# A change to a kernel

A Trainium2 kernel in raw Bass. Each change is traced through the code before it is run; then its result is given, and at the end why.

## The inputs

From the reference program:

~~~python
kernel_name = 'mk_early_fusion_d2_tok_img768_r4_3024fa'
~~~

The reference program's inputs, by name, type and shape:

~~~text
x: float32 [16, 3, 128, 128]
txt: float32 [16, 32, 192]
L0_tok_ln_weight: float32 [3840]
L0_tok_ln_bias: float32 [3840]
L0_tok_proj_weight: float32 [192, 3840]
L0_tok_proj_bias: float32 [192]
L0_attn_W_reduce: float32 [192, 96]
L0_attn_b_reduce: float32 [96]
L0_attn_W_qkv: float32 [96, 288]
L0_attn_b_qkv: float32 [288]
L0_attn_W_proj: float32 [96, 192]
L0_attn_b_proj: float32 [192]
L0_ffn_w_router: float32 [192, 8]
L0_ffn_wi: float32 [8, 192, 768]
L0_ffn_wo: float32 [8, 768, 192]
L1_attn_w_qkv: float32 [576, 192]
L1_attn_w_proj: float32 [192, 192]
L1_attn_b_proj: float32 [192]
L1_ffn_slot_params: float32 [192, 8, 4]
L1_ffn_scale: float32 []
L1_ffn_W_down: float32 [8, 192, 24]
L1_ffn_b_down: float32 [8, 24]
L1_ffn_W_up: float32 [8, 24, 192]
L1_ffn_b_up: float32 [8, 192]
~~~

## The kernel

This version passes the check below. Parts that the changes do not touch are left out, as marked.

~~~python
from contextlib import ExitStack
import concourse.bass as bass
from concourse import mybir
ALU = mybir.AluOpType
ACT = mybir.ActivationFunctionType
F32 = mybir.dt.float32
AX_X = mybir.AxisListType.X
AX_XY = mybir.AxisListType.XY
B, C, IMG, PATCH = 16, 3, 128, 16
SIDE = IMG // PATCH
IMG_TOK = SIDE * SIDE
TXT_TOK = 32
# ... lines 13 to 23 left out
J, NB, QB = 4, 3, 32
TOK = NB * 128
TILES = J * NB
# ... lines 27 to 32 left out
S = 2 * N
# ... lines 34 to 68 left out
def build(nc, xin, xhalo, txt, wtok, wtok2, lnw, lnb, tokbias, consts, wred, bred, wqkv0, bqkv0, wproj0, bproj0,
          wrouter, wi, wo, wq1, wkv1, wproj1, bproj1, slots, lscale, wdown, bdown, wup, bup, out):
    with ExitStack() as ctx:
        def sb(name, shape, dt=F32):
            return ctx.enter_context(nc.sbuf_tensor("sb_" + name, shape, dt))
        sems = {}
        def sem(name):
            if name not in sems:
                sems[name] = ctx.enter_context(nc.semaphore(name))
            return sems[name]
        def need(eng, name, count):
            if count > 0:
                eng.wait_ge(sem(name), count)
# ... lines 82 to 88 left out
        h = sb("h", [128, J, NB, D])
# ... lines 90 to 92 left out
        p_var = sb("p_var", [128, 8 + 3 * NB * J + 2 * PS_])
# ... lines 94 to 115 left out
        stat6 = sb("stat6", [128, NB, 6])
        mv_a = sb("mv_a", [128, J, NB, 2])
        rs_a = sb("rs_a", [128, J, NB])
        sd_a = sb("sd_a", [128, J, NB])
        mv_r = sb("mv_r", [128, J, NB, 2])
        dm_r = sb("dm_r", [128, NB])
        rs_r = sb("rs_r", [128, J, NB])
        xn = sb("xn", [128, NB, D])
        xnT = sb("xnT", [HD, 2, TOK])
        xrT = sb("xrT", [C1 + 1, TOK + 8])
        qT = sb("qT", [C1, TOK + 8])
        smax = sb("smax", [128, NGRP, 4 * GRP])
        ssum = sb("ssum", [128, NGRP, 4 * GRP])
        oT = sb("oT", [WP, 3, TOK])
        mid = sb("attn0_hidT_attn1", [128, 9216])
        k_exp = mid[0:C1, 0:1536].rearrange("c (r t) -> c r t", r=GRP)
        v_exp = mid[:, 1536:4608].rearrange("k (q b s c) -> k q b s c", q=2, b=4, s=SEGS)
        prob = mid[:, 4608:7680].rearrange("t (q g b r k) -> t q g b r k", q=2, g=NGRP, b=4, r=GRP)
        probT = mid[:, 7680:9216].rearrange("k (g b t) -> k g b t", g=NGRP, b=4)
        w_router = sb("w_router", [HD, 2, E])
        xn2 = sb("xn2", [128, J, NB, D])
        logits = sb("logits", [128, J + 1, NB, E])
        choice = sb("choice", [128, J, 5, 2 * E])
        r_exp = sb("r_exp", [128, TILES, E])
        r_sums = sb("r_sums", [128, 2, TILES])
        r_sum = sb("r_first_sum", [128, J, E])
        r_top = sb("r_top", [128, 3, NB])
        r_e = sb("r_e", [128, 2, NB, E])
        slot_of = sb("slot_of", [128, TILES, E])
        gate_of = sb("gate_of", [128, TILES, E])
        turn_space = sb("onehot_combT", [128, TILES * E // 2 * 128])
        onehot = turn_space[:, 0:2 * NB * E * CAP].rearrange("t (q b s) -> t q b s", q=2, b=NB)
        x_sq = turn_space[:, 0:4 * nx].rearrange("k (q t n) -> k q t n", q=4, t=KT)
        x_ss = turn_space[:, 4 * nx:4 * nx + 512].rearrange("k (q n) -> k q n", q=2)
        w_pT = turn_space[0:HD, 5 * nx:5 * nx + 2 * WP].rearrange("k (a c) -> k a c", a=2)
        combT = turn_space[:].rearrange("s (i e t) -> s i e t", i=TILES, e=E // 2)
        comb = sb("comb", [128, 2, E, PADCAP])
        ne = E * PAIRS * CAP
        xeT = x_space[:, 0:2 * ne].rearrange("k (a e g c) -> k a e g c", a=2, e=E, g=PAIRS)
        wi_sl = sb("wi_sl", [128, NW, WI_COLS])
        wo_sl = sb("wo_sl", [128, NW, FT, D])
        hidT = mid[:, 0:2 * FT * SLOTS].rearrange("f (q t s) -> f q t s", q=2, t=FT)
        e_out = w_space[:].rearrange("s (g e) d -> s g e d", g=PAIRS)
        w_q1 = sb("w_q1", [HD, 2, D])
        w_kv1 = sb("w_kv1", [HD, 2, 2 * D])
        w_proj1 = sb("w_proj1", [HD + 1, 2, D])
        kv1 = mid[:, 0:1152].rearrange("t (b n) -> t b n", b=NB)
        abs_k = mid[:, 1152:1152 + D]
        q1T = mid[0:HD, 1728:2496].rearrange("k (a t) -> k a t", a=2)
# ... lines 165 to 172 stand in the diff
        slot_s = sb("slot_s", [HD, 6, 2 * PS_])
        l_scale = sb("l_scale", [HD, 1])
        w_down = sb("w_down", [HD, 2, D])
        b_down = sb("b_down", [HD, 2])
        w_up = sb("w_up", [HD, 2, D])
        b_up = sb("b_up", [128, D])
        mv_s = sb("mv_s", [128, NB, 2])
        soft_st = sb("soft_stat", [128, 10, NB])
        xs = mid[:, 4032:4608].rearrange("t (b d) -> t b d", b=NB)
        xsT = mid[0:HD, 4608:5376].rearrange("k (a t) -> k a t", a=2)
        dspT = mid[:, 5376:5472]
        dsp = mid[:, 5472:5568].rearrange("t (b s) -> t b s", b=NB)
        dsp_bd = mid[:, 5568:5952].rearrange("t (b q s) -> t b q s", b=NB, q=4)
        cmb = mid[:, 5952:6048].rearrange("t (b s) -> t b s", b=NB)
        cmbT = mid[:, 6048:6144].rearrange("s (b t) -> s b t", b=NB)
        y_t = mid[:, 6144:6912].rearrange("s (j d) -> s j d", j=J)
        x_tT = x_space[0:HD, 0:1024].rearrange("k (a s) -> k a s", a=2)
        hidS = x_space[0:HD, 1024:2048].rearrange("k (a s) -> k a s", a=2)
        cmb_bd = x_space[:, 2048:2048 + TILES * 128].rearrange("s (j b q t) -> s j b q t", j=J, b=NB, q=4)
        c_st = sb("c_st", [128, 3, NB])
        d_st = sb("d_st", [128, 3])
        def flip(dst, src):
            rows = src.shape[0]
            return nc.tensor.transpose(dst, src, ident[0:rows, 0:rows])
        def flat(x):
            return x.rearrange("p (b t) -> p b t", b=4)
        def comb_bank(j, part):
            return ((3, 2) if j == 0 else (5, 6))[part]
        def store(eng, j, b):
            eng.dma_start(out[4 * j + b].rearrange("(k t) d -> t k d", k=NB), h[QB * b:QB * b + QB, j]
                          ).then_inc(sem("stored"), 16)
        block = ctx.enter_context(nc.Block())
        @block.sync
        def _(sp):
            def load_images(n):
                q = n % NX
                if n >= NX:
                    sp.wait_ge(sem("tok_ps"), (n - NX) // 2 + 1)
                sp.dma_start(x_k[:, q, 0:KT - 1], xin[n]).then_inc(sem(f"x_in{q}"), 16)
                sp.dma_start(x_k[0:HALO2, q, KT - 1], xhalo[n]).then_inc(sem(f"x_in{q}"), 16)
            def load_expert(e):
# ... lines 214 to 239 left out
            sp.dma_start(h[:, :, 2], txt.rearrange("(j b) t d -> (b t) j d", j=J)).then_inc(sem("txt_in"), 16)
# ... lines 241 to 243 left out
            for dst, src in [(w_red[:, :, 0:C1], wred), (w_red[:, :, C1:], wrouter), (b_red[:], bred), (w_qkv0[0:C1], wqkv0),
# ... lines 245 to 247 left out
                sp.dma_start(dst, src).then_inc(sem("attn0_in"), 16)
# ... lines 249 to 253 left out
            for dst, src in [(w_q1[:], wq1), (w_kv1[:], wkv1), (w_proj1[0:HD], wproj1),
# ... lines 255 to 257 left out
                sp.dma_start(dst, src).then_inc(sem("layer1_in"), 16)
# ... lines 259 to 262 left out
            for j in range(J):
# ... lines 264 to 268 left out
        def _(gp):
            def add_power(dst, var, rows, width, eps, n):
                own = p_var[0:rows, at[0]:at[0] + width]
                at[0] += width
                gp.tensor_scalar(own, var, eps, None, ALU.add).then_inc(sem("p_var"), 1)
                gp.wait_ge(sem("p_var"), n)
                return gp.tensor_tensor(dst, own, half[0:rows, 0:width], ALU.pow)
            at = [0]
            sets = [0]
            def then(ins):
                sets[0] += 1
                ins.then_inc(sem("setup"), 1)
                gp.wait_ge(sem("setup"), sets[0])
            then(gp.memset(prob[:], 0.0))
            then(gp.memset(half[:], -0.5))
            then(gp.memset(sel[:], 0.0))
            for c in range(4):
                then(gp.memset(sel[32 * c:32 * c + 1], 1.0))
            then(gp.memset(x_k[HALO2:128, :, KT - 1], 0.0))
            gp.sem_inc(sem("x_pad"), 1)
            then(gp.memset(xrT[:], 0.0))
            then(gp.memset(qT[:], 0.0))
            then(gp.memset(qmask[:], 0.0))
            then(gp.memset(masks[:], 0.0))
            then(gp.memset(xrT[C1:C1 + 1], 1.0))
            then(gp.memset(oT[C1:WP], 1.0))
            then(gp.memset(comb[:], 0.0))
            then(gp.memset(w_space[:, W_TILES:], 0.0))
            for b in range(4):
                then(gp.memset(qmask[QB * b:QB * b + QB, b:b + 1], 1.0))
            for a in (0, 64):
                then(gp.memset(masks[a:a + QB, 1, a:a + 64], 1.0))
                then(gp.memset(masks[a + QB:a + 64, 1, a + QB:a + 64], 1.0))
                then(gp.memset(masks[a:a + QB, 2, a + QB:a + 64], 1.0))
                then(gp.memset(masks[a:a + 64, 3, a:a + 64], 1.0))
            gp.wait_ge(sem("cst_in"), 16)
            gp.tensor_copy(w_eff[:, :, D], const("mult")).then_inc(sem("mult_ready"), 1)
            for a in (0, 64):
                then(gp.tensor_copy(masks[a:a + 64, 0, a:a + 64], const("tri", 64)[:, 0:64]))
            gp.sem_inc(sem("pads_zero"), 1)
            calls = [0]
            def token_scale(n):
                calls[0] += 1
                gp.wait_ge(sem("tok_var"), n + 1)
                add_power(tok_stat[:, n % 2, 4:5], tok_stat[:, n % 2, 3:4], 128, 1, LN_EPS, calls[0]
                          ).then_inc(sem("tok_rs"), 1)
            def norm_scale(name, j, dst, mv):
# ... lines 316 to 337 stand in the diff
            gp.wait_ge(sem("eo_ps"), 2 * E)
            gp.memset(o1T[HD:HD + 1, 0], 1.0).then_inc(sem("pads_zero"), 1)
            gp.wait_ge(sem("pads_zero"), 2)
            def soft_scale(j):
                gp.wait_ge(sem("s_var"), 2 * j + 2)
# ... lines 343 to 349 stand in the diff
        def _(pe):
            def free(**counts):
                for name, count in counts.items():
                    pe.wait_ge(sem(name), count)
            def patch_tile(j, blk, t):
                bank, at = TOK_AT[j][blk]
                rows = 128 if t < KT - 1 else HALO2
                for b in range(4):
                    cols = slice(IMG_TOK * (b % 2) + QB * blk, IMG_TOK * (b % 2) + QB * blk + QB)
                    nc.tensor.matmul(PS[QB * b:QB * b + QB, bank, at:at + D + 1], x_k[0:rows, (2 * j + b // 2) % NX, t, cols],
                                     w_eff[0:rows, t], start=(t == 0), stop=(t == KT - 1))
            def weight_sums():
                pe.wait_ge(sem("lnwb_in"), 32)
                for t in range(KT):
                    for k in range(5 * t, min(5 * t + 5, W_TILES)):
                        if k in W_CHUNKS:
                            pe.wait_ge(sem(f"wtok_in{W_CHUNKS.index(k)}"), 16)
                        if k < WIDE_TILES:
                            nc.tensor.matmul(PS[:, 0, 0:D], ln_b[:, k:k + 1].to_broadcast([128, 128]), w_tok[:, k],
                                             start=(k == 0), stop=False)
                        else:
                            m = k - WIDE_TILES
                            c = m % 4 * 32
                            nc.tensor.matmul(PS[c:c + 32, 2, 0:D], ln_b[:, k:k + 1].to_broadcast([128, 32]), w_tok[:, k],
                                             start=(m < 4), stop=(m > W_TILES - WIDE_TILES - 4))
                    if t == KT - 1:
                        pe.wait_ge(sem("wtok2_in"), 16)
                        nc.tensor.matmul(PS[0:32, 2, 0:D], ln_b[0:HALO2, W_TILES:W_TILES + 1].to_broadcast([HALO2, 32]),
                                         w_tok2[:], start=False, stop=True)
                    if t == 0:
                        pe.wait_ge(sem("cst_in"), 16)
                    pe.wait_ge(sem("w_eff"), t + 1)
                    rows, c = (128 if t < KT - 1 else HALO2), t % 4 * 32
                    mm = nc.tensor.matmul(PS[c:c + 32, 1, 0:D], ones[0:rows, 0:32], w_eff[0:rows, t, 0:D],
                                          start=(t < 4), stop=(t >= 4))
                    if t == KT - 1:
                        mm.then_inc(sem("sums_ps"), 1)
                    if t == 3:
                        pe.wait_ge(sem("x_in0"), 32)
                        pe.wait_ge(sem("x_in1"), 32)
                        pe.wait_ge(sem("mult_ready"), 1)
                    for u in FIRST_TILES.get(t, ()):
# ... lines 392 to 433 left out
            def turn_inputs(j):
                if j == 0:
                    pe.wait_ge(sem("bias_row"), 2)
                for blk in range(NB):
                    pe.wait_ge(sem("a_xn"), NB * j + blk + 1)
                    for kh in range(2):
                        dst = flat(PS[0:HD, kh, 0:TOK])[:, :, blk * QB:(blk + 1) * QB]
                        mm = flip(dst, xn[:, blk, kh * HD:(kh + 1) * HD])
                mm.then_inc(sem("a_xnT_ps"), 1)
# ... lines 443 to 501 left out
            def count_choices(j):
                pe.wait_ge(sem("r_choice"), 2 * j + 2)
                dst = PS[:, 4, TOK:TOK + NB * 2 * E].rearrange("t (b e) -> t b e", b=NB)
                nc.tensor.matmul(dst, masks[:, 0], choice[:, j, 0:5:2], start=True, stop=False, skip_group_check=True)
                nc.tensor.matmul(dst[:, 1:3], masks[:, 1], choice[:, j, 0:2], start=False, stop=False, skip_group_check=True)
                nc.tensor.matmul(dst[:, 0:2], masks[:, 2], choice[:, j, 3:5], start=False, stop=False, skip_group_check=True)
                nc.tensor.matmul(dst[:, :, E:], masks[:, 3], r_sum[:, j].unsqueeze(1).to_broadcast([128, NB, E]),
                                 start=False, stop=True, skip_group_check=True).then_inc(sem("r_count_ps"), 1)
            def dispatch(j):
                use = DISP_USE[j]
                banks = DISP_BANKS[use % 3]
                for blk in range(NB):
                    pe.wait_ge(sem("r_xn"), NB * j + blk + 1)
                    pe.wait_ge(sem("onehot"), NB * j + blk + 1)
                    for hf in range(2):
                        rows = slice(64 * hf, 64 * hf + 64)
                        mm = nc.tensor.matmul(PS[:, banks[hf], 0:E * CAP], xn2[rows, j, blk, 0:128], onehot[rows, j % 2, blk],
                                              start=(blk == 0), stop=(blk == NB - 1), skip_group_check=True)
                mm.then_inc(sem("disp_ps"), 1)
            def dispatch_tails(p):
                use = TAIL_USE[p]
                banks = DISP_BANKS[use % 3]
                for blk in range(NB):
                    for z in range(2):
                        if blk == 0:
                            pe.wait_ge(sem("r_xn"), NB * (2 * p + z) + NB)
                            pe.wait_ge(sem("onehot"), NB * (2 * p + z) + NB)
                        for hf in range(2):
                            rows = slice(64 * hf, 64 * hf + 64)
                            mm = nc.tensor.matmul(PS[z * DT:(z + 1) * DT, banks[hf], 0:E * CAP], xn2[rows, 2 * p + z, blk, 128:D],
# ... lines 532 to 591 left out
            def turn_linear(j):
                need(pe, "b_q1T", j)
                for blk in range(NB):
                    pe.wait_ge(sem("b_xn"), NB * j + blk + 1)
                    for kh in range(2):
                        mm = flip(PS[0:HD, kh, blk * 128:(blk + 1) * 128], xn[:, blk, kh * HD:(kh + 1) * HD])
                mm.then_inc(sem("b_xnT_ps"), 1)
# ... lines 599 to 642 left out
            def linear_outputs(j):
# ... lines 644 to 647 left out
                for mh in range(2):
                    for b in range(4):
                        dst = PS[0:HD, 1 + mh, 0:TOK].rearrange("k (x b t) -> k b x t", x=NB, b=4)[:, b]
                        src = q1T[:, mh].rearrange("k (x b t) -> k b x t", x=NB, b=4)[:, b]
                        mm = nc.tensor.matmul(dst, kv_bd[:, b, mh], src, start=True, stop=True)
# ... lines 653 to 666 left out
            def turn_soft(j):
                pe.wait_ge(sem("moe_h"), 2 * J)
# ... lines 669 to 695 left out
            def soft_hidden(a, b):
                pe.wait_ge(sem("s_xtT"), b)
                if a == 0:
                    pe.wait_ge(sem("b_q1T"), J)
                    pe.wait_ge(sem("b_o1T"), J)
# ... lines 701 to 707 left out
            def slot_outputs(j):
                pe.wait_ge(sem("s_hidm"), 4 if j == J - 1 else 2)
                if j == 0:
                    pe.wait_ge(sem("b_h"), 2 * J)
                if j == 1:
                    pe.wait_ge(sem("s_xtT"), J)
# ... lines 714 to 718 left out
            def token_outputs(j):
                pe.wait_ge(sem("s_yt"), j + 1)
                pe.wait_ge(sem("s_cmbbd"), j + 1)
                if j == 0:
                    pe.wait_ge(sem("s_lgT"), J)
                    pe.wait_ge(sem("s_dexp"), J)
# ... lines 725 to 962 left out
        def _(act):
# ... lines 964 to 980 left out
            def keep_inputs(j):
                act.wait_ge(sem("a_xnT_ps"), j + 1)
# ... lines 983 to 998 left out
            def keep_keys(j):
# ... lines 1000 to 1002 left out
                for r in range(GRP):
                    nc.scalar.activation(k_exp[:, r], PS[0:C1, 0, 0:TOK], ACT.Copy, scale=hm[:, r:r + 1]
# ... lines 1005 to 1011 left out
            def exp_scores(j, g):
                act.wait_ge(sem("a_sub"), NGRP * j + g + 1)
                pr = prob[:, j % 2, g].rearrange("t b r k -> t (b r) k")[:, :, 0:SEG]
                nc.scalar.activation(pr, pr, ACT.Exp, scale=SCALE0).then_inc(sem("a_exp"), 1)
# ... lines 1016 to 1051 left out
            def keep_linear_inputs(j):
                act.wait_ge(sem("b_xnT_ps"), j + 1)
# ... lines 1054 to 1232 left out
            for j in range(J):
# ... lines 1234 to 1237 left out
        def _(ve):
            def fold_weights():
# ... lines 1240 to 1243 left out
                for t in range(KT - 1):
                    shifts = range(5 * t, 5 * t + 5) if t < KT_IN else range(5 * t, 5 * t + 1)
                    for k in shifts:
                        if k > 0 and k in W_CHUNKS:
                            ve.wait_ge(sem(f"wtok_in{W_CHUNKS.index(k)}"), 16)
                        dst = w_eff[:, t, 0:D]
                        if k == shifts[0]:
                            ins = ve.tensor_scalar(dst, w_tok[:, k], ln_w[:, k:k + 1], None, ALU.mult)
                        else:
                            ve.wait_ge(sem("fold"), n)
                            ins = ve.scalar_tensor_tensor(dst, w_tok[:, k], ln_w[:, k:k + 1], dst, ALU.mult, ALU.add)
# ... lines 1255 to 1260 left out
                ve.tensor_scalar(w_eff[0:HALO2, KT - 1, 0:D], w_tok2[:], ln_w[0:HALO2, W_TILES:W_TILES + 1], None,
                                 ALU.mult).then_inc(sem("w_eff"), 1)
            def keep_sums():
                ve.wait_ge(sem("spread_ps"), 1)
                ve.wait_ge(sem("tokbias_in"), 16)
                ve.tensor_tensor(bias_row[:], PS[:, 0, 0:D], tok_bias[:], ALU.add).then_inc(sem("bias_row"), 1)
                ve.tensor_copy(col_sum[:], PS[:, 0, D:2 * D]).then_inc(sem("bias_row"), 1)
                ve.wait_ge(sem("bias_row"), 2)
            def token_rows(n):
                bank, at = TOK_AT[n // 2][n % 2]
                ps, st = PS[:, bank, at:at + D + 1], tok_stat[:, n % 2]
                sq = PS[:, bank, SQ_AT + n % 2:SQ_AT + n % 2 + 1]
                ve.wait_ge(sem("tok_ps"), n // 2 + 1)
                ve.tensor_scalar(st[:, 0:1], ps[:, D:D + 1], -1.0 / PATCH_DIM, None, ALU.mult).then_inc(sem("tok_m"), 1)
                ve.wait_ge(sem("tok_m"), 2 * n + 1)
                ve.tensor_tensor(st[:, 2:3], st[:, 0:1], st[:, 0:1], ALU.mult).then_inc(sem("tok_m"), 1)
                ve.scalar_tensor_tensor(tok_mid[:, n % 2], col_sum[:], st[:, 0:1], ps[:, 0:D], ALU.mult, ALU.add
                                        ).then_inc(sem("tok_mid"), 1)
                ve.wait_ge(sem("tok_m"), 2 * n + 2)
                ve.scalar_tensor_tensor(st[:, 3:4], sq, 1.0 / PATCH_DIM, st[:, 2:3], ALU.mult, ALU.subtract
                                        ).then_inc(sem("tok_var"), 1)
            def token_write(n):
                ve.wait_ge(sem("tok_rs"), n + 1)
                ve.wait_ge(sem("tok_mid"), n + 1)
                ve.scalar_tensor_tensor(h[:, n // 2, n % 2], tok_mid[:, n % 2], tok_stat[:, n % 2, 4:5], bias_row[:],
                                        ALU.mult, ALU.add).then_inc(sem("h_tok"), 1)
            stats = [0]
            def moments(name, j, mv):
                for blk in range(NB):
                    ve.bn_stats(stat6[:, blk], h[:, j, blk]).then_inc(sem("stat6"), 1)
                for blk in range(NB):
                    stats[0] += 1
                    ve.wait_ge(sem("stat6"), stats[0])
                    ve.bn_aggr(mv[:, blk], stat6[:, blk]).then_inc(sem(name + "_mv"), 1)
            def normalize(name, j, dst, mv, scale):
                for blk in range(NB):
                    ve.tensor_scalar(dst[:, blk], h[:, j, blk], mv[:, blk, 0:1], scale[:, blk:blk + 1], ALU.subtract, ALU.mult
                                     ).then_inc(sem(name), 1)
            def first_moments(j):
                ve.wait_ge(sem("h_tok"), 2 * j + 2)
                if j == 0:
                    ve.wait_ge(sem("txt_in"), 16)
# ... lines 1303 to 1310 stand in the diff
                ve.tensor_copy(w_px[:, D:D + E], PS[0:WP, 7, 2 * WP:2 * WP + E]).then_inc(sem("w_px"), 1)
                ve.tensor_copy(w_px[C1:C1 + E, D + E:PX], ident[C1:C1 + E, C1:C1 + E]).then_inc(sem("w_px"), 1)
                ve.tensor_copy(col_router[:], PS[:, 7, 2 * WP + E:2 * WP + 2 * E]).then_inc(sem("col_router"), 1)
                ve.wait_ge(sem("col_router"), 1)
            def head_values():
                ve.wait_ge(sem("attn0_in"), 16 * ATTN0_DMAS)
                ve.tensor_tensor(w_v4[:].rearrange("c r (g k) -> c r g k", g=NGRP),
                                 w_qkv0[:, 2 * C1:3 * C1].rearrange("c (g k) -> c g k", g=NGRP).unsqueeze(1)
                                 .to_broadcast([C1 + 1, GRP, NGRP, 32]),
                                 v_mask[:].unsqueeze(2).to_broadcast([C1 + 1, GRP, NGRP, 32]), ALU.mult).then_inc(sem("w_v4"), 1)
            every_key = [128, 4 * GRP, SEG]
            def score_view(g):
                return PS[:, 5 + g, 0:TOK].rearrange("t (h k) -> t h k", k=SEG)
            def prob_view(j, g):
                return prob[:, j % 2, g].rearrange("t b r k -> t (b r) k")[:, :, 0:SEG]
            def score_max(j, g):
                n = NGRP * j + g
                ve.wait_ge(sem("a_s_ps"), j + 1)
                ve.tensor_reduce(smax[:, g], score_view(g), AX_X, ALU.max).then_inc(sem("a_max"), 1)
                ve.wait_ge(sem("a_max"), n + 1)
                need(ve, "a_probT_ps", n + 1 - 2 * NGRP)
                if n == 0:
                    ve.wait_ge(sem("pads_zero"), 1)
                ve.tensor_tensor(prob_view(j, g), score_view(g), smax[:, g].unsqueeze(2).to_broadcast(every_key), ALU.subtract
                                 ).then_inc(sem("a_sub"), 1)
            def score_norm(j, g):
                n = NGRP * j + g
                ve.wait_ge(sem("a_exp"), n + 1)
                ve.tensor_reduce(ssum[:, g], prob_view(j, g), AX_X, ALU.add).then_inc(sem("a_sum"), 1)
                ve.wait_ge(sem("a_sum"), 2 * n + 1)
                ve.reciprocal(ssum[:, g], ssum[:, g]).then_inc(sem("a_sum"), 1)
                ve.wait_ge(sem("a_sum"), 2 * n + 2)
                ve.tensor_tensor(prob_view(j, g), prob_view(j, g), ssum[:, g].unsqueeze(2).to_broadcast(every_key), ALU.mult
                                 ).then_inc(sem("a_prob"), 1)
            steps = [0]
            def then(ins):
                steps[0] += 1
                ins.then_inc(sem("r_step"), 1)
                ve.wait_ge(sem("r_step"), steps[0])
            def wide(x, n=NB):
                return x.unsqueeze(2).to_broadcast([128, n, E])
            def add_attention(j):
                ve.wait_ge(sem("a_proj_ps"), j + 1)
                px = PS[:, 2:4].rearrange("t a c -> t (a c)").rearrange("t (b c) -> t b c", c=256)[:, 0:NB]
                ve.tensor_tensor(h[:, j], h[:, j], px[:, :, 0:D], ALU.add).then_inc(sem("a_h"), 1)
                ve.wait_ge(sem("a_sd"), j + 1)
                then(ve.tensor_tensor(logits[:, j], px[:, :, D + E:PX], wide(sd_a[:, j]), ALU.mult))
                ve.tensor_tensor(logits[:, j], logits[:, j], px[:, :, D:D + E], ALU.add).then_inc(sem("r_part"), 1)
            def route_moments(j):
                ve.wait_ge(sem("a_h"), j + 1)
                moments("r", j, mv_r[:, j])
            def route_logits(j):
                ve.wait_ge(sem("r_mv"), NB * j + NB)
                then(ve.tensor_tensor(dm_r[:], mv_a[:, j, :, 0], mv_r[:, j, :, 0], ALU.subtract))
# ... lines 1365 to 1373 stand in the diff
                return choice[:, j, 0:5:2, E:]
            def choose_first(j):
                lg = logits[:, J]
                ve.wait_ge(sem("r_logit"), j + 1)
                then(ve.tensor_reduce(r_top[:, 0], lg, AX_X, ALU.max))
                then(ve.tensor_tensor(r_exp[:, NB * j:NB * j + NB], lg, wide(r_top[:, 0]), ALU.subtract))
            def scale_routes(j):
                own = r_exp[:, NB * j:NB * j + NB]
                ve.wait_ge(sem("r_rs"), j + 1)
                ve.tensor_tensor(own, own, wide(rs_r[:, j]), ALU.mult).then_inc(sem("r_shift"), 1)
            def choose(j):
                lg = logits[:, J]
                rev = const("rev").unsqueeze(1).to_broadcast([128, NB, E])
                def pick(src, best, dst):
                    then(ve.tensor_tensor(r_e[:, 0], src, wide(best), ALU.is_equal))
                    then(ve.tensor_tensor(r_e[:, 0], r_e[:, 0], rev, ALU.mult))
                    then(ve.tensor_reduce(r_top[:, 1], r_e[:, 0], AX_X, ALU.max))
                    then(ve.tensor_tensor(dst, r_e[:, 0], wide(r_top[:, 1]), ALU.is_equal))
                pick(lg, r_top[:, 0], first_of(j))
                then(ve.scalar_tensor_tensor(r_e[:, 1], first_of(j), -3e38, lg, ALU.mult, ALU.add))
                ve.tensor_reduce(r_sum[:, j], first_of(j).rearrange("t b e -> t e b"), AX_X, ALU.add).then_inc(sem("r_choice"), 1)
                then(ve.tensor_reduce(r_top[:, 2], r_e[:, 1], AX_X, ALU.max))
                pick(r_e[:, 1], r_top[:, 2], second_of(j))
                ve.tensor_tensor(choice[:, j, 1:4:2], choice[:, j, 0:3:2], choice[:, j, 2:5:2], ALU.add).then_inc(sem("r_choice"), 1)
            def place(j):
                a = NB * j
                ve.wait_ge(sem("r_count_ps"), j + 1)
                count = PS[:, 4, TOK:TOK + NB * 2 * E].rearrange("t (b e) -> t b e", b=NB)
                then(ve.tensor_tensor(r_e[:, 0], first_of(j), count[:, :, 0:E], ALU.mult))
                ve.tensor_tensor(r_e[:, 1], second_of(j), count[:, :, E:], ALU.mult).then_inc(sem("r_counted"), 1)
                ve.wait_ge(sem("r_counted"), j + 1)
                then(ve.scalar_tensor_tensor(slot_of[:, a:a + NB], r_e[:, 0], -1.0, r_e[:, 1], ALU.add, ALU.add))
            def gates():
                ve.wait_ge(sem("r_exp"), J)
                then(ve.tensor_reduce(r_sums[:, 0], r_exp[:], AX_X, ALU.add))
                then(ve.reciprocal(r_sums[:, 1], r_sums[:, 0]))
                then(ve.tensor_tensor(r_exp[:], r_exp[:], wide(r_sums[:, 1], TILES), ALU.mult))
                for j in range(J):
                    then(ve.tensor_tensor(gate_of[:, NB * j:NB * j + NB], first_of(j), second_of(j), ALU.add))
                then(ve.tensor_tensor(gate_of[:], gate_of[:], r_exp[:], ALU.mult))
            iota = const("iota").unsqueeze(1).to_broadcast([128, E, CAP])
            def slots_of(i):
# ... lines 1416 to 1433 left out
                                 slot_sq[:].rearrange("k a (n s) -> k a s n", n=NS), AX_X, ALU.add).then_inc(sem("slot_step"), 1)
                ve.wait_ge(sem("slot_step"), 2)
                ve.tensor_scalar(slot_s[:, 0], slot_s[:, 3], TINY, None, ALU.max).then_inc(sem("slot_ss"), 1)
                ve.wait_ge(sem("slot_rs"), 1)
                ve.tensor_tensor(slot_s[:, 5], slot_s[:, 3], slot_s[:, 4], ALU.mult).then_inc(sem("slot_step"), 1)
                ve.wait_ge(sem("slot_step"), 3)
                ve.tensor_scalar(slot_s[:, 1], slot_s[:, 5], L2_EPS, None, ALU.add).then_inc(sem("slot_step"), 1)
                ve.wait_ge(sem("slot_step"), 4)
                ve.reciprocal(slot_s[:, 2], slot_s[:, 1]).then_inc(sem("slot_step"), 1)
                ve.wait_ge(sem("slot_step"), 5)
                ve.tensor_scalar(slot_s[:, 5], slot_s[:, 2], l_scale[:], None, ALU.mult).then_inc(sem("slot_step"), 1)
                ve.wait_ge(sem("slot_step"), 6)
                for a in range(2):
                    ve.tensor_tensor(slot_n[:, a].rearrange("k (n s) -> k n s", n=NS),
                                     slot_raw[:, a].rearrange("k (n s) -> k n s", n=NS),
                                     slot_s[:, 5, a * PS_:(a + 1) * PS_].unsqueeze(1).to_broadcast([HD, NS, PS_]), ALU.mult
                                     ).then_inc(sem("slot_n"), 1)
            def build_comb(i):
                need(ve, "combT_ps", i - 1)
                if i == 0:
                    ve.wait_ge(sem("pads_zero"), 1)
                cm = comb[:, i % 2, :, 0:CAP]
                ve.tensor_tensor(cm, iota, slots_of(i), ALU.is_equal).then_inc(sem("comb_hot"), 1)
                ve.wait_ge(sem("comb_hot"), i + 1)
                ve.tensor_tensor(cm, cm, gate_of[:, i].unsqueeze(2).to_broadcast([128, E, CAP]), ALU.mult).then_inc(sem("comb"), 1)
            def keep_expert(e):
                if e == 0:
                    ve.wait_ge(sem("pads_zero"), 1)
                for hf in range(2):
                    ve.wait_ge(sem("eo_ps"), 2 * e + hf + 1)
                    for z in range(2):
                        ve.tensor_copy(e_out[64 * (e % 2):64 * (e % 2) + CAP, hf * 4 + z:hf * 4 + z + 3:2, e // 2],
                                       PS[64 * z:64 * z + CAP, 4 + hf, 0:2 * D].rearrange("s (g d) -> s g d", g=2)
                                       ).then_inc(sem("e_out"), 1)
            def add_experts(j, part):
                ve.wait_ge(sem("moe_ps"), 2 * j + part + 1)
                if part == 0:
                    ve.tensor_tensor(h[:, j, 0:2], h[:, j, 0:2],
                                     PS[:, comb_bank(j, 0), 0:2 * D].rearrange("t (b d) -> t b d", b=2), ALU.add
                                     ).then_inc(sem("moe_h"), 1)
                else:
# ... lines 1475 to 1485 stand in the diff
                ve.tensor_reduce(abs_k, kv1[:, :, 0:D].rearrange("t b n -> t n b"), AX_X, ALU.add,
                                 apply_absolute_value=True).then_inc(sem("b_absk"), 1)
            def query_norms(j):
                ve.wait_ge(sem("b_q1T"), j + 1)
                for mh in range(2):
                    ve.tensor_reduce(den[:, 0, 4 * mh:4 * mh + 4], q1T[:, mh].rearrange("k (x b t) -> k b x t", x=NB, b=4),
                                     AX_XY, ALU.add, apply_absolute_value=True).then_inc(sem("b_den"), 1)
                ve.wait_ge(sem("b_den"), 5 * j + 2)
                ve.tensor_scalar(den[:, 1], den[:, 0], L1_EPS, None, ALU.max).then_inc(sem("b_den"), 1)
            def norm_products(j):
                ve.wait_ge(sem("b_ka_ps"), j + 1)
                ve.tensor_scalar(den[:, 2], PS[0:HD, 6, 300:308], L1_EPS, None, ALU.max).then_inc(sem("b_knorm"), 1)
                ve.wait_ge(sem("b_knorm"), j + 1)
                ve.wait_ge(sem("b_den"), 5 * j + 3)
                ve.reciprocal(den[:, 3:5], den[:, 1:3]).then_inc(sem("b_den"), 1)
                ve.wait_ge(sem("b_den"), 5 * j + 4)
                ve.tensor_tensor(den[:, 5], den[:, 3], den[:, 4], ALU.mult).then_inc(sem("b_den"), 1)
            def scale_queries(j):
                ve.wait_ge(sem("b_den"), 5 * j + 5)
                for mh in range(2):
                    qv = q1T[:, mh].rearrange("k (x b t) -> k x b t", x=NB, b=4)
                    by = den[:, 5, 4 * mh:4 * mh + 4].unsqueeze(1).unsqueeze(3).to_broadcast([HD, NB, 4, QB])
                    ve.tensor_tensor(qv, qv, by, ALU.mult).then_inc(sem("b_qs"), 1)
            def own_heads(j):
                l1m = const("l1mask", HD).unsqueeze(1).unsqueeze(1).to_broadcast([HD, 4, 2, HD])
                ve.wait_ge(sem("b_kvp_ps"), j + 1)
                need(ve, "b_oT_ps", j)
                ve.tensor_tensor(kv_bd[:], PS[0:HD, 1:5, 0:D].rearrange("k b (a n) -> k b a n", a=2), l1m, ALU.mult
                                 ).then_inc(sem("b_kvbd"), 1)
            def add_linear(j, part):
                ve.wait_ge(sem("b_proj_ps"), 2 * j + part + 1)
                if part == 0:
                    ve.tensor_tensor(h[:, j, 0:2], h[:, j, 0:2], PS[:, 3, 0:2 * D].rearrange("t (b d) -> t b d", b=2), ALU.add
                                     ).then_inc(sem("b_h"), 1)
                else:
                    ve.tensor_tensor(h[:, j, 2], h[:, j, 2], PS[:, 4, 0:D], ALU.add).then_inc(sem("b_h"), 1)
            def soft_moments(j):
                ve.wait_ge(sem("b_h"), 2 * j + 2)
                moments("s", j, mv_s)
                ve.wait_ge(sem("s_mv"), NB * j + NB)
                ve.tensor_scalar(soft_st[:, 0], mv_s[:, :, 1], LN_EPS, None, ALU.add).then_inc(sem("s_var"), 1)
                ve.tensor_scalar(soft_st[:, 1], mv_s[:, :, 1], TINY, None, ALU.max).then_inc(sem("s_var"), 1)
            def soft_norm(j):
# ... lines 1529 to 1538 left out
                normalize("s_xs", j, xs, mv_s, soft_st[:, 4])
# ... lines 1540 to 1546 left out
            def token_shift(j):
                ve.wait_ge(sem("s_soft"), 5 * j + 1)
                ve.tensor_tensor(cmb[:], cmb[:], c_st[:, 0].unsqueeze(2).to_broadcast([128, NB, NP]), ALU.subtract
# ... lines 1550 to 1592 left out
            keep_sums()
            token_rows(0)
            token_rows(1)
            token_write(0)
            token_write(1)
            first_moments(0)
            head_values()
            first_norm(0)
            token_rows(2)
            token_rows(3)
            token_write(2)
            token_write(3)
            first_moments(1)
            first_norm(1)
            token_rows(4)
            token_rows(5)
            token_write(4)
            score_max(0, 0)
            score_max(0, 1)
            token_write(5)
            first_moments(2)
            score_norm(0, 0)
            score_norm(0, 1)
            score_max(0, 2)
            first_norm(2)
            score_norm(0, 2)
            token_rows(6)
            token_rows(7)
            token_write(6)
            token_write(7)
            first_moments(3)
            keep_projection()
            score_max(1, 0)
            score_max(1, 1)
            score_max(1, 2)
            first_norm(3)
            score_norm(1, 0)
            score_norm(1, 1)
            score_norm(1, 2)
            add_attention(0)
            route_moments(0)
            route_logits(0)
# ... lines 1635 to 1641 stand in the diff
            score_norm(2, 0)
            score_norm(2, 1)
            score_max(2, 2)
            mark_slots(0)
            add_attention(1)
            route_moments(1)
# ... lines 1648 to 1654 stand in the diff
            score_max(3, 1)
            score_norm(3, 0)
            score_norm(3, 1)
            place(1)
            mark_slots(1)
            score_max(3, 2)
            add_attention(2)
            score_norm(3, 2)
            route_moments(2)
# ... lines 1664 to 1670 stand in the diff
            route_moments(3)
# ... lines 1672 to 1678 stand in the diff
            keep_tails(0)
            scale_routes(3)
            keep_tails(1)
            gates()
            slot_norms()
            build_comb(0)
            build_comb(1)
            for e in range(E):
                keep_expert(e)
                if e < 5:
                    build_comb(2 * e + 2)
                    build_comb(2 * e + 3)
# ... lines 1691 to 1701 stand in the diff
            add_experts(2, 1)
# ... lines 1703 to 1709 stand in the diff
            add_experts(3, 1)
            linear_moments(3)
            own_heads(1)
            query_norms(1)
            add_linear(0, 0)
            norm_products(1)
# ... lines 1716 to 1722 stand in the diff
            norm_products(2)
            scale_queries(2)
            add_linear(1, 0)
            soft_max(0)
            token_shift(0)
            add_linear(1, 1)
            slot_weights(0)
            own_heads(2)
            soft_moments(1)
            token_weights(0)
            soft_norm(1)
            key_norms(3)
            add_linear(2, 0)
            soft_max(1)
            add_linear(2, 1)
            slot_weights(1)
            token_shift(1)
            soft_moments(2)
            query_norms(3)
            norm_products(3)
            scale_queries(3)
            soft_norm(2)
            own_heads(3)
            token_weights(1)
            soft_max(2)
            token_shift(2)
            slot_weights(2)
            add_linear(3, 0)
            add_linear(3, 1)
            soft_moments(3)
            token_weights(2)
            soft_norm(3)
            soft_max(3)
            token_shift(3)
            slot_weights(3)
            token_weights(3)
            keep_own(0, 0, 3)
            add_up_bias(0)
            keep_own(1, 3, 4)
            add_up_bias(1)
            add_soft(0)
# ... lines 1764 to 1856 left out
~~~

## The check

Each version is built for the chip and then run in the instruction-level simulator with its race detector on. The run must end, and the outputs must be finite and agree with the reference within bounds. A version can fail by a data race, a semaphore race, a deadlock, NaN or inf, wrong values, a read of memory that it has not written, or a refusal by the build. The simulator fills memory that was never written with NaN and refuses most reads of bytes that still belong to an earlier tile.

## Change 1, to the kernel above

~~~diff
--- before.py
+++ after.py
@@ -165,8 +165,8 @@
         kv_bd = mid[0:HD, 2496:3264].rearrange("k (b a n) -> k b a n", b=4, a=2)
         o1T = mid[0:HD + 1, 3264:4032].rearrange("k (a t) -> k a t", a=2)
         den = sb("den", [HD, 6, 8])
-        mv_b = sb("mv_b", [128, NB, 2])
-        rs_b = sb("rs_b", [128, NB])
+        mv_b = sb("mv_b", [128, J, NB, 2])
+        rs_b = sb("rs_b", [128, J, NB])
         slot_raw = sb("slot_raw", [HD, 2, NP])
         slot_sq = sb("slot_sq", [HD, 2, NP])
         slot_n = sb("slot_n", [HD, 2, NP])
@@ -316,22 +316,34 @@
                 calls[0] += 1
                 gp.wait_ge(sem(name + "_mv"), NB * j + NB)
                 add_power(dst, mv[:, :, 1], 128, NB, LN_EPS, calls[0]).then_inc(sem(name + "_rs"), 1)
+            def normalize(name, j, dst, mv, scale, ready):
+                gp.wait_ge(sem(ready), j + 1)
+                for blk in range(NB):
+                    gp.tensor_scalar(dst[:, blk], h[:, j, blk], mv[:, blk, 0:1], scale[:, blk:blk + 1], ALU.subtract, ALU.mult
+                                     ).then_inc(sem(name), 1)
+            def first_norm(j):
+                norm_scale("a", j, rs_a[:, j], mv_a[:, j])
+                need(gp, "a_xnT_ps", j)
+                normalize("a_xn", j, xn, mv_a[:, j], rs_a[:, j], "a_rs")
+            def route_norm(j):
+                norm_scale("r", j, rs_r[:, j], mv_r[:, j])
+                normalize("r_xn", j, xn2[:, j], mv_r[:, j], rs_r[:, j], "r_rs")
             token_scale(0)
             token_scale(1)
-            norm_scale("a", 0, rs_a[:, 0], mv_a[:, 0])
+            first_norm(0)
             token_scale(2)
             token_scale(3)
-            norm_scale("a", 1, rs_a[:, 1], mv_a[:, 1])
+            first_norm(1)
             token_scale(4)
             token_scale(5)
-            norm_scale("a", 2, rs_a[:, 2], mv_a[:, 2])
+            first_norm(2)
             token_scale(6)
             token_scale(7)
-            norm_scale("a", 3, rs_a[:, 3], mv_a[:, 3])
-            norm_scale("r", 0, rs_r[:, 0], mv_r[:, 0])
-            norm_scale("r", 1, rs_r[:, 1], mv_r[:, 1])
-            norm_scale("r", 2, rs_r[:, 2], mv_r[:, 2])
-            norm_scale("r", 3, rs_r[:, 3], mv_r[:, 3])
+            first_norm(3)
+            route_norm(0)
+            route_norm(1)
+            route_norm(2)
+            route_norm(3)
             calls[0] += 1
             gp.wait_ge(sem("slot_ss"), 1)
             add_power(slot_s[:, 4], slot_s[:, 0], HD, 2 * PS_, 0.0, calls[0]).then_inc(sem("slot_rs"), 1)
@@ -343,7 +355,9 @@
                 gp.tensor_tensor(soft_st[:, 2:4].rearrange("t a b -> t (a b)"), soft_st[:, 0:2].rearrange("t a b -> t (a b)"),
                                  half[:, 0:2 * NB], ALU.pow).then_inc(sem("s_rs"), 1)
             for j in range(J):
-                norm_scale("b", j, rs_b[:], mv_b)
+                need(gp, "b_xnT_ps", j)
+                norm_scale("b", j, rs_b[:, j], mv_b[:, j])
+                normalize("b_xn", j, xn, mv_b[:, j], rs_b[:, j], "b_rs")
             for j in range(J):
                 soft_scale(j)
         @block.tensor
@@ -1303,8 +1317,6 @@
                 moments("a", j, mv_a[:, j])
             def first_norm(j):
                 ve.wait_ge(sem("a_rs"), j + 1)
-                need(ve, "a_xnT_ps", j)
-                normalize("a_xn", j, xn, mv_a[:, j], rs_a[:, j])
                 ve.scalar_tensor_tensor(sd_a[:, j], mv_a[:, j, :, 1], LN_EPS, rs_a[:, j], ALU.add, ALU.mult).then_inc(sem("a_sd"), 1)
             def keep_projection():
                 ve.wait_ge(sem("w_px_ps"), 1)
@@ -1365,9 +1377,6 @@
                 then(ve.tensor_tensor(logits[:, J], wide(dm_r[:]), col_router[:].unsqueeze(1).to_broadcast([128, NB, E]), ALU.mult))
                 ve.wait_ge(sem("r_part"), j + 1)
                 ve.tensor_tensor(logits[:, J], logits[:, J], logits[:, j], ALU.add).then_inc(sem("r_logit"), 1)
-            def route_norm(j):
-                ve.wait_ge(sem("r_rs"), j + 1)
-                normalize("r_xn", j, xn2[:, j], mv_r[:, j], rs_r[:, j])
             def first_of(j):
                 return choice[:, j, 0:5:2, 0:E]
             def second_of(j):
@@ -1475,11 +1484,7 @@
                     ve.tensor_tensor(h[:, j, 2], h[:, j, 2], PS[:, comb_bank(j, 1), 0:D], ALU.add).then_inc(sem("moe_h"), 1)
             def linear_moments(j):
                 ve.wait_ge(sem("moe_h"), 2 * j + 2)
-                moments("b", j, mv_b)
-            def linear_norm(j):
-                ve.wait_ge(sem("b_rs"), j + 1)
-                need(ve, "b_xnT_ps", j)
-                normalize("b_xn", j, xn, mv_b, rs_b)
+                moments("b", j, mv_b[:, j])
             def key_norms(j):
                 ve.wait_ge(sem("b_kv"), NB * j + NB)
                 need(ve, "b_ka_ps", j)
@@ -1635,7 +1640,6 @@
             choose_first(0)
             choose(0)
             scale_routes(0)
-            route_norm(0)
             score_max(2, 0)
             score_max(2, 1)
             place(0)
@@ -1648,7 +1652,6 @@
             route_logits(1)
             choose_first(1)
             choose(1)
-            route_norm(1)
             score_norm(2, 2)
             score_max(3, 0)
             scale_routes(1)
@@ -1664,7 +1667,6 @@
             route_logits(2)
             choose_first(2)
             choose(2)
-            route_norm(2)
             scale_routes(2)
             place(2)
             add_attention(3)
@@ -1672,7 +1674,6 @@
             route_logits(3)
             choose_first(3)
             choose(3)
-            route_norm(3)
             mark_slots(2)
             place(3)
             mark_slots(3)
@@ -1691,11 +1692,9 @@
             add_experts(0, 0)
             add_experts(0, 1)
             linear_moments(0)
-            linear_norm(0)
             add_experts(1, 0)
             add_experts(1, 1)
             linear_moments(1)
-            linear_norm(1)
             add_experts(2, 0)
             query_norms(0)
             key_norms(0)
@@ -1703,7 +1702,6 @@
             linear_moments(2)
             own_heads(0)
             norm_products(0)
-            linear_norm(2)
             scale_queries(0)
             add_experts(3, 0)
             key_norms(1)
@@ -1716,7 +1714,6 @@
             scale_queries(1)
             add_linear(0, 1)
             soft_moments(0)
-            linear_norm(3)
             soft_norm(0)
             key_norms(2)
             query_norms(2)
~~~

### Trace

1. Hunks in order.
 - `mv_b`, `rs_b` gain a J dimension (SBUF only).
 - GpSimd gains `normalize`, `first_norm`, `route_norm`. They read `h`, `mv_*`, `rs_*`; write `xn`, `xn2`; increment `a_xn`, `r_xn`; wait on `a_rs`, `r_rs`, `a_xnT_ps`.
 - The GpSimd calls are replaced in place. Its b loop gains `need(gp, "b_xnT_ps", j)` and `normalize("b_xn", ...)`.
 - VectorE `first_norm` keeps the `a_rs` wait and `sd_a`, and loses the `a_xnT_ps` wait and the normalize.
 - VectorE `route_norm` and `linear_norm` and their calls go. `linear_moments` writes `mv_b[:, j]`.

2. Space and operands. `mv_b` grows 24 to 96 bytes per partition and `rs_b` 12 to 48, so 108 bytes in all. The new instruction is a `tensor_scalar` on GpSimd with fp32 SBUF input `h[:, j, blk]`, SBUF output, and two [128,1] scalars of the same dtype. No PSUM operand occurs; the Trainium skill's PSUM page bars GpSimd from PSUM only. `gp.tensor_scalar` is already issued in `add_power`, there with an immediate; the skill states no bar on pointer scalars for GpSimd. The slices `mv[:, blk, 0:1]` and `scale[:, blk:blk + 1]` have the right shape for each caller: `mv_a[:, j]` is [128,3,2] and `rs_a[:, j]` is [128,3].

3. Are the reads on GpSimd ordered after their writers? For j=0, VectorE waits `h_tok` 2 and `txt_in` 16, issues `bn_stats` (stat6 1..3), waits each, and issues `bn_aggr`, raising `a_mv` to 3. GpSimd waits `a_mv` 3 in `norm_scale`, so both `mv_a[:, 0]` and `h[:, 0]` are settled. `rs_a` is GpSimd's own write, and consecutive Pool instructions are no barrier, but `gp.wait_ge(sem(ready), j + 1)` waits `a_rs` 1. j=3 waits `a_mv` 12 and `a_rs` 4. The r form waits `r_mv` 3j+3 and `r_rs` j+1. The b form waits `b_mv` 3j+3 and `b_rs` j+1. Closed.

4. Can VectorE overwrite `h` while GpSimd still reads it? After the a form the next write is `add_attention(j)`, behind `a_proj_ps` j+1. That PE result descends from `turn_inputs(j)`, which waits `a_xn` up to 3j+3. After the r form the next write is `add_experts(j)`, behind `moe_ps`; PE waited `r_xn` in `dispatch` and `dispatch_tails` before the experts. After the b form it is `add_linear(j)`, behind `b_proj_ps`, after PE waited `b_xn` 3j+3. Closed by these PE waits.

5. Is `xn` overwritten before PE has turned it? `first_norm(1)` waits `a_xnT_ps` 1 and `first_norm(3)` waits 3. The b loop at j=0 has no `b_xnT_ps` wait, but `gp.wait_ge(sem("eo_ps"), 2 * E)` precedes it, and expert outputs come after `turn_inputs(3)` on PE, whose MATMULs complete in program order. At j=1..3, `b_xnT_ps` 1..3 is waited. `xn2[:, j]` is written once per j.

6. Counts. Each of `a_xn`, `r_xn`, `b_xn` now has GpSimd as its only printed incrementer: 3 per j, 12 in total, matching `NB * j + blk + 1`. Each Q7 core is FIFO, and an instruction completes when all eight cores have finished, so the second increment cannot precede the first. `calls` still advances once per `norm_scale` and the order is unchanged, so `p_var` counts match.

7. Does the in-order GpSimd stall now form a cycle? `first_norm(1)` blocks on `a_xnT_ps` 1 before `token_scale(4)`. Formerly VectorE blocked on that before `token_rows(4)`, which feeds `tok_var` 5, so the dependency existed. `first_norm(2)` and `token_scale(6)` repeat it with `token_rows(6)`. `first_norm(3)` stands before `route_norm(0)`, which needs `route_moments(0)`; that was behind the old `first_norm(3)` too. In the b loop, `b_xnT_ps` 3 now stands before `soft_scale(0)`; its result is used by `soft_norm(0)`, formerly behind `linear_norm(3)` with the same wait. No new cycle.

8. Does VectorE lose a wait it relied on? `scale_routes(j)` still waits `r_rs`. `mv_b` no longer needs protection from GpSimd reads, being per j. `stat6` is reused by `linear_moments(1)` after `linear_moments(0)`: the `moe_h` 4 wait is met by `add_experts(1, 1)`, a later VectorE instruction than those `bn_aggr`s on a FIFO engine. Closed.

9. Does PE lose ordering that came with a VectorE increment? The old `b_xn` for j=2 followed `own_heads(0)`, which reads `PS[0:HD, 1:5, 0:D]`, and `turn_linear(2)` writes bank 1 without waiting `b_kvbd`. GpSimd can now signal straight after `linear_moments(2)`. Is this a PSUM collision? `turn_linear(2)` also has `need(pe, "b_q1T", j)`, so `b_q1T` 2. `q1T` is a single buffer, so its second filling must follow PE's read of the first in `linear_outputs(0)`. That read takes the result of `scale_queries(0)`, which on VectorE stands after `own_heads(0)` and `norm_products(0)`. So bank 1 has been read. For j=3, `b_q1T` 3 gives `scale_queries(1)`, after `own_heads(1)`.

10. For j=3 the old signal also followed `add_linear(0, 0)` and `add_linear(0, 1)`, which read banks 3 and 4. The waits before later writes to those banks are in left-out lines. The same per-j hazard exists for `add_linear(1, ...)` and `add_linear(2, ...)`, after which no `b_xn` remained in the old program, so those lines must carry their own wait there. Turn banks 0 and 1 do not touch banks 3 and 4.

11. Same question for a and r. Between `first_moments(0)` and its norm lay `head_values`, which has its own `w_v4` semaphore; the waiting line is left out. For j=2 lay `score_norm` and `score_max(0, 2)`, on banks 5 to 7, not turn banks 0 and 1; later rounds needed their own ordering. For j=3 lay `keep_projection`, with `w_px`, and `score_max(1, ...)`. For r, `dispatch` also waits `onehot` 3j+blk+1, from `mark_slots(j)`, later on VectorE than the old `route_norm(j)`. That closes r.

12. Weighing. Data, counts and arithmetic are unchanged: fp32 subtract then multiply. The riskiest new access is the early `turn_linear(2)` write to bank 1 against `own_heads(0)`, closed by `need(pe, "b_q1T", j)`. The residual risk is an ordering in left-out PE lines that leaned on VectorE's old increments. The forecast is a pass.

Verdict before the run: it passes the check (chance of passing: 85 in 100).

### Result

The version passed the check. It also gave the right result on a Trainium2 chip.

## Why change 1 passed

A near version failed with a data race:

~~~text
RaceCondition: Single-core race (core 0)
WRITE(sb_mv_b) without proper synchronization with prior op READ(sb_mv_b) which is Pool instruction #96, but this WRITE is only synchronized with Pool instructions through #94.
Prior Instruction I-331 :  PL TensorScalarPtr wait:S[b_mv]>=3 out=[dt.float32@sb_p_var_set+40:[[52, 128], [1, 3]]] in=[dt.float32@sb_mv_b_set+1:[[6, 128], [2, 3]], 0.00001] op0=AluOpType.add reverse0=False op1=AluOpType.bypass reverse1=False apply_transpose=False is_tensor_scalar_addr=False is_scalar_tensor_tensor=False is_tensor_tensor_scan=False negate_second_output=False  update:S[p_var]++1
[cut]
~~~

From that version to this one:

~~~diff
--- before.py
+++ after.py
@@ -166,6 +166,6 @@
         o1T = mid[0:HD + 1, 3264:4032].rearrange("k (a t) -> k a t", a=2)
         den = sb("den", [HD, 6, 8])
-        mv_b = sb("mv_b", [128, NB, 2])
-        rs_b = sb("rs_b", [128, NB])
+        mv_b = sb("mv_b", [128, J, NB, 2])
+        rs_b = sb("rs_b", [128, J, NB])
         slot_raw = sb("slot_raw", [HD, 2, NP])
         slot_sq = sb("slot_sq", [HD, 2, NP])
@@ -357,6 +357,6 @@
             for j in range(J):
                 need(gp, "b_xnT_ps", j)
-                norm_scale("b", j, rs_b[:], mv_b)
-                normalize("b_xn", j, xn, mv_b, rs_b, "b_rs")
+                norm_scale("b", j, rs_b[:, j], mv_b[:, j])
+                normalize("b_xn", j, xn, mv_b[:, j], rs_b[:, j], "b_rs")
             for j in range(J):
                 soft_scale(j)
@@ -1485,5 +1485,5 @@
             def linear_moments(j):
                 ve.wait_ge(sem("moe_h"), 2 * j + 2)
-                moments("b", j, mv_b)
+                moments("b", j, mv_b[:, j])
             def key_norms(j):
                 ve.wait_ge(sem("b_kv"), NB * j + NB)
~~~

The easiest place to break was `mv_b`. The old `linear_norm` made VectorE wait `ve.wait_ge(sem("b_rs"), j + 1)` before the next `linear_moments` could rewrite the statistics. Change 1 deletes that wait, so VectorE goes from `linear_moments(0)` to `linear_moments(1)` behind `moe_h` 4, which says nothing of Pool's reads.

The near version kept one `mv_b` of [128, NB, 2]. Its message names the prior read: the Pool `add` waiting `S[b_mv]>=3` and reading `sb_mv_b_set+1:[[6, 128], [2, 3]]`, the j=0 variances, as instruction #96. The write is ordered only through Pool #94. The writing instruction is cut; it is likely a `bn_aggr` of `linear_moments(1)`.

The fix is `mv_b = sb("mv_b", [128, J, NB, 2])` with `moments("b", j, mv_b[:, j])`: each j owns its bytes, which are written once and read after `b_mv` reaches 3j+3. Both Pool reads, in `norm_scale` and in `normalize`, are covered.

The wider `rs_b` answers nothing in the message. Pool writes and reads it, and `need(gp, "b_xnT_ps", j)` already stands ahead of the next write.

The rule that decides the case comes from the message: a write must be ordered after an earlier read of the same bytes on another engine. The code shows which wait had supplied that order.

The trace in hindsight. The forecast was right. Step 8 decided it in one clause: "`mv_b` no longer needs protection from GpSimd reads, being per j." Step 12 instead ranked `turn_linear(2)` as riskiest.

One statement is false, in step 11: "`score_norm` and `score_max(0, 2)`, on banks 5 to 7". `score_norm` reads `prob` in SBUF, and `score_max(0, 2)` reads bank 5 + 2 = 7 only. The conclusion about turn banks 0 and 1 stands.

Step 9's refill of `q1T`, step 10's waits for banks 3 and 4, and step 11's `w_v4` wait rested on left-out lines. The race detector met no fault there, and the chip run gave the right result.

To carry over. When a normalize moves from VectorE to GpSimd, list the waits deleted with it and ask which buffer they kept from being rewritten. Here the `b_rs` wait had guarded a single `mv_b`, and one slice per j replaces it.
